# A change to a kernel

A Trainium2 kernel in Tile. Each change is traced through the code before it is run; then its result is given, and at the end why.

## The reference

~~~python
import numpy as np
import jax
import jax.numpy as jnp
def _softmax(x, axis=-1):
    return jax.nn.softmax(x, axis=axis)
def _gelu(x):
    return jax.nn.gelu(x, approximate=True)
def _silu(x):
    return jax.nn.silu(x)
def _sigmoid(x):
    return jax.nn.sigmoid(x)
def _layernorm(x, axis=-1, eps=1e-05):
    m = jnp.mean(x, axis=axis, keepdims=True)
    v = jnp.var(x, axis=axis, keepdims=True)
    return (x - m) / jnp.sqrt(v + eps)
def _scatter_add(tgt, idx, src, axis=0):
    return tgt.at[idx].add(src)
def _segment_sum(src, seg, n):
    return jax.ops.segment_sum(src, seg, n)
kernel_name = 'mk_pixart_seq_d1_seqx_r4_8f379d'
def setup_inputs(seed: int=0):
    np.random.seed(seed)
    _w = jnp.asarray
    def _rec_inputs():
        import jax
        import jax.numpy as jnp
        _rk = jax.random.key(seed)
        x = -0.0003929 + 0.9999 * jax.random.normal(jax.random.fold_in(_rk, 1), (8, 512, 256), jnp.float32)
        _lenS = 512 - jax.random.randint(jax.random.fold_in(_rk, 7), (8,), 0, max(1, 512 // 4) + 1, jnp.int32)
        _lenS2 = 64 - jax.random.randint(jax.random.fold_in(_rk, 8), (8,), 0, max(1, 64 // 4) + 1, jnp.int32)
        cond_1024 = 0.00782532 + 1.00527 * jax.random.normal(jax.random.fold_in(_rk, 11), (8, 256), jnp.float32)
        _ctx_1024P = jax.random.normal(jax.random.fold_in(_rk, 12), (8, 16, 256), jnp.float32)
        _ctx_1024c = jax.random.dirichlet(jax.random.fold_in(_rk, 512), 0.3 * jnp.ones((16,), jnp.float32), (8, 64))
        _ctx_1024t = jnp.einsum('bsk,bkd->bsd', _ctx_1024c, _ctx_1024P)
        _ctx_1024t = _ctx_1024t * jax.lax.rsqrt(jnp.mean(jnp.square(_ctx_1024t)) + 1e-12) * 0.953939
        ctx_1024 = -0.000761806 + 0.999296 * (_ctx_1024t + 0.3 * jax.random.normal(jax.random.fold_in(_rk, 612), (8, 64, 256), jnp.float32))
        return (x, cond_1024, ctx_1024)
    x, cond_1024, ctx_1024 = _rec_inputs()
    def _L0_xcond_setup():
        import jax, jax.numpy as jnp
        import numpy as np
        H = 256
        RH = 2 * H
        E = 3
        B, T, P = (8, 512, 64)
        LN_EPS = 1e-05
        def _layer_norm(x, gamma, beta):
            mu = jnp.mean(x, axis=-1, keepdims=True)
            var = jnp.mean(jnp.square(x - mu), axis=-1, keepdims=True)
            return (x - mu) * jax.lax.rsqrt(var + LN_EPS) * gamma + beta
        key = jax.random.key(seed)
        ks = jax.random.split(key, 24)
        s = lambda fan_in: 1.0 / np.sqrt(fan_in)
        inp = {'mix_hidden_states': jax.random.normal(ks[0], (B, T, H), jnp.float32), 'global_anchor': jax.random.normal(ks[1], (B, H), jnp.float32), 'prototype_bank': jax.random.normal(ks[2], (B, P, H), jnp.float32), 'ln_gamma': jnp.ones((H,), jnp.float32), 'ln_beta': jnp.zeros((H,), jnp.float32), 'Wq': jax.random.normal(ks[3], (H, H), jnp.float32) * s(H), 'Wk': jax.random.normal(ks[4], (H, H), jnp.float32) * s(H), 'Wv': jax.random.normal(ks[5], (H, H), jnp.float32) * s(H), 'router_W': jax.random.normal(ks[6], (3 * H, E), jnp.float32) * s(3 * H), 'router_b': jnp.zeros((E,), jnp.float32), 'e_w1': jax.random.normal(ks[7], (E, 3 * H, RH), jnp.float32) * s(3 * H), 'e_b1': jnp.zeros((E, RH), jnp.float32), 'e_w2': jax.random.normal(ks[8], (E, RH, H), jnp.float32) * s(RH), 'e_b2': jnp.zeros((E, H), jnp.float32), 'gate_w1': jax.random.normal(ks[9], (3 * H, H), jnp.float32) * s(3 * H), 'gate_b1': jnp.zeros((H,), jnp.float32), 'gate_w2': jax.random.normal(ks[10], (H, H), jnp.float32) * s(H), 'gate_b2': jnp.zeros((H,), jnp.float32), 'out_w': jax.random.normal(ks[11], (H, H), jnp.float32) * s(H), 'out_b': jnp.zeros((H,), jnp.float32)}
        return inp
    _L0_xcond_all = _L0_xcond_setup()
    _L0_xcond_in = {k: v for k, v in _L0_xcond_all.items() if k in ('ln_gamma', 'ln_beta', 'Wq', 'Wk', 'Wv', 'router_W', 'router_b', 'e_w1', 'e_b1', 'e_w2', 'e_b2', 'gate_w1', 'gate_b1', 'gate_w2', 'gate_b2', 'out_w', 'out_b')}
    del _L0_xcond_all
    return {'x': x, 'cond_1024': cond_1024, 'ctx_1024': ctx_1024, 'L0_xcond_ln_gamma': _L0_xcond_in['ln_gamma'], 'L0_xcond_ln_beta': _L0_xcond_in['ln_beta'], 'L0_xcond_Wq': _L0_xcond_in['Wq'], 'L0_xcond_Wk': _L0_xcond_in['Wk'], 'L0_xcond_Wv': _L0_xcond_in['Wv'], 'L0_xcond_router_W': _L0_xcond_in['router_W'], 'L0_xcond_router_b': _L0_xcond_in['router_b'], 'L0_xcond_e_w1': _L0_xcond_in['e_w1'], 'L0_xcond_e_b1': _L0_xcond_in['e_b1'], 'L0_xcond_e_w2': _L0_xcond_in['e_w2'], 'L0_xcond_e_b2': _L0_xcond_in['e_b2'], 'L0_xcond_gate_w1': _L0_xcond_in['gate_w1'], 'L0_xcond_gate_b1': _L0_xcond_in['gate_b1'], 'L0_xcond_gate_w2': _L0_xcond_in['gate_w2'], 'L0_xcond_gate_b2': _L0_xcond_in['gate_b2'], 'L0_xcond_out_w': _L0_xcond_in['out_w'], 'L0_xcond_out_b': _L0_xcond_in['out_b']}
def reference(x, cond_1024, ctx_1024, L0_xcond_ln_gamma, L0_xcond_ln_beta, L0_xcond_Wq, L0_xcond_Wk, L0_xcond_Wv, L0_xcond_router_W, L0_xcond_router_b, L0_xcond_e_w1, L0_xcond_e_b1, L0_xcond_e_w2, L0_xcond_e_b2, L0_xcond_gate_w1, L0_xcond_gate_b1, L0_xcond_gate_w2, L0_xcond_gate_b2, L0_xcond_out_w, L0_xcond_out_b):
    import jax
    import jax.numpy as jnp
    def _L0_xcond_ref(mix_hidden_states, global_anchor, prototype_bank, ln_gamma, ln_beta, Wq, Wk, Wv, router_W, router_b, e_w1, e_b1, e_w2, e_b2, gate_w1, gate_b1, gate_w2, gate_b2, out_w, out_b):
        import jax, jax.numpy as jnp
        import numpy as np
        H = 256
        RH = 2 * H
        E = 3
        B, T, P = (8, 512, 64)
        LN_EPS = 1e-05
        def _layer_norm(x, gamma, beta):
            mu = jnp.mean(x, axis=-1, keepdims=True)
            var = jnp.mean(jnp.square(x - mu), axis=-1, keepdims=True)
            return (x - mu) * jax.lax.rsqrt(var + LN_EPS) * gamma + beta
        x = mix_hidden_states
        nx = _layer_norm(x, ln_gamma, ln_beta)
        q = nx @ Wq
        k = prototype_bank @ Wk
        v = prototype_bank @ Wv
        scores = jnp.einsum('bth,bph->btp', q, k) * H ** (-0.5)
        weights = jax.nn.softmax(scores, axis=-1)
        evidence = jnp.einsum('btp,bph->bth', weights, v)
        anchor = jnp.broadcast_to(global_anchor[:, None, :], nx.shape)
        combined = jnp.concatenate([nx, evidence, anchor], axis=-1)
        router_logits = combined @ router_W + router_b
        router_probs = jax.nn.softmax(router_logits, axis=-1)
        h = jax.nn.silu(jnp.einsum('btc,ecr->bter', combined, e_w1) + e_b1)
        expert_out = jnp.einsum('bter,erh->bteh', h, e_w2) + e_b2
        routed = jnp.sum(expert_out * router_probs[..., None], axis=-2)
        g = jax.nn.sigmoid(jax.nn.silu(combined @ gate_w1 + gate_b1) @ gate_w2 + gate_b2)
        refined_delta = g * (routed @ out_w + out_b)
        return x + refined_delta
    x = _L0_xcond_ref(x, cond_1024, ctx_1024, L0_xcond_ln_gamma, L0_xcond_ln_beta, L0_xcond_Wq, L0_xcond_Wk, L0_xcond_Wv, L0_xcond_router_W, L0_xcond_router_b, L0_xcond_e_w1, L0_xcond_e_b1, L0_xcond_e_w2, L0_xcond_e_b2, L0_xcond_gate_w1, L0_xcond_gate_b1, L0_xcond_gate_w2, L0_xcond_gate_b2, L0_xcond_out_w, L0_xcond_out_b)
    return x
_drawn_inputs = setup_inputs
def setup_inputs(seed=0):
    import zlib
    import numpy as np
    out = dict(_drawn_inputs(seed))
    spreads = {'L0_xcond_ln_gamma': (1.0, 0.2),
     'L0_xcond_ln_beta': (0.0, 0.622),
     'L0_xcond_router_b': (0.0, 0.8),
     'L0_xcond_e_b1': (0.0, 0.41),
     'L0_xcond_e_b2': (0.0, 0.1),
     'L0_xcond_gate_b1': (0.0, 0.8),
     'L0_xcond_gate_b2': (0.0, 0.8),
     'L0_xcond_out_b': (0.0, 0.1)}
    factors = {}
    for name, (base, spread) in spreads.items():
        noise = np.random.default_rng([zlib.crc32(name.encode()), seed]).standard_normal(out[name].shape)
        drawn = base * np.exp(spread * noise) if base else spread * noise
        out[name] = jnp.asarray(drawn.astype(out[name].dtype))
    for name, factor in factors.items():
        out[name] = (out[name] * factor).astype(out[name].dtype)
    return out
~~~

## The kernel

This version passes the check below. Parts that the changes do not touch are left out, as marked.

~~~python
from contextlib import ExitStack
import concourse.bass as bass
import concourse.tile as tile
from concourse import mybir
from concourse.masks import make_identity
from concourse._compat import with_exitstack
F32 = mybir.dt.float32
AF = mybir.ActivationFunctionType
ALU = mybir.AluOpType
AX = mybir.AxisListType
PSUM = bass.MemoryType.PSUM
@with_exitstack
# ... lines 13 to 36 left out
):
    nc = tc.nc
    P = 128
    B, T, H = x.shape
    CT = context.shape[1]
    E, C3, RH = e_w1.shape
    KH = H // P
    NT = T // P
    RC = RH // P
    NE = E * RC
# ... lines 47 to 49 left out
    ED = E - 1
    NP = B // 2
    LN_EPS = 1e-5
    SCALE = float(H) ** -0.5
    const = ctx.enter_context(tc.tile_pool(name="const", bufs=1))
    dram = ctx.enter_context(tc.tile_pool(name="dram", bufs=2, space=bass.MemoryType.DRAM))
    setup = ctx.enter_context(tc.tile_pool(name="setup", bufs=2))
    xpool = ctx.enter_context(tc.tile_pool(name="xpool", bufs=2))
    npool = ctx.enter_context(tc.tile_pool(name="npool", bufs=2))
    work = ctx.enter_context(tc.tile_pool(name="work", bufs=2))
# ... lines 60 to 79 left out
    def gpsimd_behind(column):
        nc.gpsimd.tensor_copy(behind_t, column)
# ... lines 82 to 84 left out
    TB = 32
    NH = T // 2
    NJ = NH // TB
# ... lines 88 to 102 left out
    def load_x_blocks(b):
        S["xb", b] = xpool.tile([P, KH, T], F32, tag="xb", name=f"xb_{b}")
# ... lines 105 to 141 left out
    for src, n in (
        (e_b1.rearrange("e (c p) -> (e c) p", p=P), NE),
        (gate_b1.rearrange("(c p) -> c p", p=P), KH),
        (ln_gamma.rearrange("(c p) -> c p", p=P), KH),
        (ln_beta.rearrange("(c p) -> c p", p=P), KH),
        (gate_b2.rearrange("(c p) -> c p", p=P), KH),
# ... lines 148 to 168 left out
    S1, S2, S4 = range(3)
    def load_first(g, part):
        src, n = (e_w1[g], RH) if g < E else (gate_w1, H)
# ... lines 172 to 177 left out
    def load_anchor(g):
        src = e_w1[g] if g < E else gate_w1
        nc.sync.dma_start(wa[g], rows_of(src[anchor, :]))
    def combine(a, sums, add):
        (a11, a12), (a21, a22) = a
        s1, s2, s4 = sums
        add(s1, a21, a22, ALU.add)
        add(s2, s1, a11, ALU.subtract)
        add(a21, a11, a21, ALU.subtract)
        add(s4, a12, s2, ALU.subtract)
# ... lines 188 to 209 left out
    QB = 32
# ... lines 211 to 229 left out
        for _ in range(n):
# ... lines 231 to 298 left out
    def router_anchor():
# ... lines 300 to 309 left out
        dst = rrow.rearrange("e (i j) -> e j i", i=2)
        src = ps[:ED, :B].rearrange("e (j i) -> e j i", i=2)
        nc.scalar.activation(dst, src, AF.Identity, bias=rb_c[:, 0:1])
# ... lines 313 to 345 left out
    def turned(ps, rows_of_k, weights, first):
        for k in range(KH):
            w = weights[:, k, :].rearrange("p (c i f) -> p i c f", i=P // QB, f=QB)
            for i in range(P // QB):
                dst = ps[i * QB : (i + 1) * QB, first : first + weights.shape[2] // (P // QB)]
# ... lines 351 to 364 left out
        blocks = work.tile([P, KH, T], F32, tag="xg", name="ar_blocks", bufs=1)[:, 0, :]
# ... lines 366 to 379 left out
    w2o = const.tile([P, NE, H], F32, tag="w2o", name="w2o")
    w2s = const.tile([P, 3, NE // 2, P], F32, tag="w2s", name="w2s")
    HC = P // 2
    wsub = const.tile([P, 2, 3, E, HC], F32, tag="wsub", name="wsub")
# ... lines 384 to 390 left out
    def load_blocks(dst, src, halved=0):
        for k, plane in enumerate(dst):
            for i in range(P // TB):
                lo = k * P + i * TB
                n = NH if k * (P // TB) + i < halved else T
                for t in range(0, T, n):
                    nc.sync.dma_start(
                        plane[i * TB : (i + 1) * TB, t : t + n].rearrange("r (j c) -> r j c", c=TB),
                        src[t : t + n, lo : lo + TB].rearrange("(j r) c -> r j c", r=TB),
# ... lines 400 to 403 left out
    def load_second(e):
        if e + 1 < E:
            block = xpool.tile([P, KH, RH], F32, tag="xb", name=f"w2_{e}")
            w2[e] = [block[:, k, :] for k in range(KH)]
        else:
            block = wsub.rearrange("p a s e c -> p (a s e c)")
            w2[e] = [block[:, k * RH : (k + 1) * RH] for k in range(KH)]
        load_blocks(w2[e], e_w2[e])
    def transpose_second(u):
        e, i = u // 2, 2 * (u % 2)
        if u == 0:
            w2["T"] = [
                work.tile([P, T], F32, tag="r22", name="w2T_0", bufs=1),
                work.tile([P, 2, NJ, TB], F32, tag="w", name="w2T_1", bufs=1).rearrange(
# ... lines 418 to 420 left out
        for k in range(KH):
            nc.vector.transpose(
                w2["T"][u % 2][:, k * H : (k + 1) * H], w2[e][k][:, i * P : (i + 2) * P]
            )
    def second_layer(u):
        e, i = u // 2, 2 * (u % 2)
        ps = bank((4, 6, 7, 3)[u % 4], f"ps_w2o_{u}")
        for d in range(2):
            for k in range(KH):
                c = k * H + d * P
                nc.tensor.matmul(
                    ps[:, d * H : (d + 1) * H], w2["T"][u % 2][:, c : c + P], ow_sb[:, k, :],
                    start=(k == 0), stop=(k == KH - 1),
                )
        c = e * RC + i
        nc.scalar.copy(w2o[:, c : c + 2, :].rearrange("p c n -> p (c n)"), ps)
        if i:
# ... lines 438 to 481 stand in the diff
        (b11, b12), (b21, b22) = sub_blocks(j, p)
        t1, t2 = S["sub", j][p]
        return {
            1: (a11, b11), 2: (a12, b21), 3: (s4, b22), 4: (a22, b21),
            5: (s1, t1), 6: (s2, t2), 7: (a21, b12),
        }[n]
    def combine_second(e):
        a = w2o[:, e * RC : (e + 1) * RC, :].rearrange("p (q k) (i c) -> p q k i c", k=2, i=2)
        combine(
            [[a[:, :, k, i, :] for k in range(2)] for i in range(2)],
            [w2s[:, s, e * RC // 2 : (e + 1) * RC // 2, :] for s in (S1, S2, S4)],
            nc.gpsimd.tensor_tensor,
        )
    def second_bias():
        nc.vector.tensor_copy(b2o, ar["b2"].rearrange("p (i e) -> p i e", e=QB)[:, :, :E])
        for i in range(KH):
            nc.vector.tensor_scalar(
                b2o[:, i, 1:], b2o[:, i, 1:], b2o[:, i, 0:1], None, ALU.subtract
            )
        nc.vector.tensor_tensor(b2o[:, :, 0], b2o[:, :, 0], ob_c, ALU.add)
    S = {}
    def statistics(b, t0, t1):
        j, i = b // 2, b % 2
        if b % 2 == 0 and t0 == 0:
            S["mv", j] = work.tile([P, 2, NT, nc.vector.BN_AGGR_DIM], F32, tag="mv", name=f"mv_{j}")
            S["sd", j] = work.tile([P, 2, NT], F32, tag="sd", name=f"sd_{j}")
        for t in range(t0, t1):
            st = work.tile([P, nc.vector.BN_STATS_DIM], F32, tag="st", name=f"st_{b}_{t}")
# ... lines 510 to 513 left out
    def normalize(b, t0=0, t1=NT):
        mv, sd = (S[n, b // 2][:, b % 2] for n in ("mv", "sd"))
        if t0 == 0:
            S["rstd", b] = work.tile([P, NT], F32, tag="rstd", name=f"rstd_{b}")
# ... lines 518 to 520 left out
        for t in range(t0, t1):
            nc.vector.tensor_scalar(
                xn[:, t, :], x_sb[b][:, t, :], mv[:, t, 0:1], rstd[:, t : t + 1], ALU.subtract, ALU.mult
            )
        S["xn", b] = xn
    def scale_x(dst, k, src, vector):
        if vector:
            nc.vector.tensor_scalar(
                dst, src, gamma_c[:, k : k + 1], beta_c[:, k : k + 1], ALU.mult, ALU.add
# ... lines 530 to 573 left out
    def regroup_x(b):
        xg = work.tile([P, KH, T], F32, tag="xg", name=f"xg_{b}", bufs=1)
        load_blocks([xg[:, k, :] for k in range(KH)], S["xd", b // 2][b % 2])
        S["xg", b] = xg
    def transpose_blocks(b):
        xg = S.pop(("xg", b))
        nxT = npool.tile([P, KH, T], F32, tag="nxT", name=f"nxT_{b}")
        S["nxT", b] = nxT
        for k in range(KH):
            nc.vector.transpose(nxT[:, k, :], xg[:, k, :])
            scale_x(nxT[:, k, :], k, nxT[:, k, :], False)
    def combine_x(j, engine, ts=range(4)):
        b11, b21, b12, b22 = (S["nxT", 2 * j + i][:, k, :] for i in range(2) for k in range(KH))
        if 0 in ts:
            S["T", j] = work.tile([P, 3, T], F32, tag="T", name=f"T_{j}", bufs=1)
        t1, t2, t4 = (S["T", j][:, i, :] for i in range(3))
        t3 = b12
        for i, (dst, p, q) in enumerate(((t1, b12, b11), (t2, b22, t1), (t3, b22, b12), (t4, b21, t2))):
            if i in ts:
                engine.tensor_tensor(dst, p, q, ALU.subtract)
    def scores(j):
        ps = misc(f"ps_s_{j}")
        for g in range(2):
            for k in range(KH):
                for i, h in SIDES:
                    nc.tensor.matmul(
                        ps[side(i, h), g * NH : (g + 1) * NH],
                        mr[:, k, 2 * j + i, g * TB : (g + 1) * TB],
                        S["nxT", 2 * j + i][:, k, h * NH : (h + 1) * NH],
# ... lines 603 to 606 left out
    def exponents(j):
        ps = S.pop(("ps_s", j))
        w = work.tile([P, 2, NJ, TB], F32, tag="w", name=f"w_{j}", bufs=1)
        S["w", j] = w
        tokens = w.rearrange("p g j c -> p j g c")
        nc.vector.transpose(w.rearrange("p g j c -> p (g j c)"), ps)
        (nc.scalar.copy if j else nc.vector.tensor_copy)(logits(j)[:, 1, :], w[:, 0, :, 0])
        nc.vector.memset(w[:, 0, :, 0], 0.0)
        mx = work.tile([P, NJ], F32, tag="mx", name=f"mx_{j}")
        nc.vector.tensor_reduce(mx, tokens, AX.XY, ALU.max)
        sm = work.tile([P, NJ], F32, tag="sm", name=f"sm_{j}")
        S["sm", j] = sm
        if j == 0:
            nc.vector.tensor_tensor(w, w, by_token(mx), ALU.subtract)
            nc.scalar.activation(w, w, AF.Exp, scale=SCALE)
            return
        nmx = work.tile([P, NJ], F32, tag="nmx", name=f"nmx_{j}")
        nc.vector.tensor_scalar_mul(nmx, mx, -SCALE)
        for t in range(NJ):
            nc.scalar.activation(
                w[:, :, t, :], w[:, :, t, :], AF.Exp, bias=nmx[:, t : t + 1], scale=SCALE,
                accum_out=sm[:, t : t + 1],
            )
    def sum_weights(j):
        nc.vector.tensor_reduce(
            S["sm", j], S["w", j].rearrange("p g j c -> p j g c"), AX.XY, ALU.add
        )
    def by_token(a):
        return a.unsqueeze(1).unsqueeze(3).to_broadcast([P, 2, NJ, TB])
    def softmax(j):
        w, sm = S["w", j], S.pop(("sm", j))
        rs = work.tile([P, NJ], F32, tag="rs", name=f"rs_{j}")
        nc.vector.reciprocal(rs, sm)
        nc.vector.tensor_tensor(w, w, by_token(rs), ALU.mult)
    def turn_weights(j):
        wT, w = work.tile([P, T], F32, tag="wT", name=f"wT_{j}", bufs=1), S["w", j]
        S["wT", j] = wT
        nc.vector.transpose(wT, w.rearrange("p g j c -> p (g j c)"))
        for i, h in SIDES:
            nc.vector.transpose(
                wT[side(i, 1 - h), h * NH : (h + 1) * NH],
                w[side(i, h), 1 - h, :, :].rearrange("p j c -> p (j c)"),
            )
    def evidence_logits(j):
        w, vr = S["w", j], S["vr", j]
        S["le", j] = le = work.tile([P, ED, NJ], F32, tag="le", name=f"le_{j}")
        for e in range(ED):
            pv = work.tile([P, 2, NJ, TB], F32, tag="pv", name=f"pv_{j}_{e}", bufs=1)
            nc.vector.tensor_tensor(
                pv, w, vr[:, e, :, :].unsqueeze(2).to_broadcast([P, 2, NJ, TB]), ALU.mult
# ... lines 657 to 660 left out
    def router_logits(j):
        lg, le = S["lg", j], S.pop(("le", j))
        nc.vector.tensor_tensor(
            lg[:, 1:, :], lg[:, 1:, :], rbias[:, j, :].unsqueeze(2).to_broadcast([P, ED, NJ]), ALU.add
        )
        nc.vector.tensor_tensor(lg[:, 1:, :], le, lg[:, 1:, :], ALU.add)
        mx = work.tile([P, NJ], F32, tag="rmx", name=f"rmx_{j}")
        nc.vector.tensor_reduce(mx, lg.rearrange("p e j -> p j e"), AX.X, ALU.max)
        nc.vector.tensor_tensor(
            lg, lg, mx.unsqueeze(1).to_broadcast([P, E, NJ]), ALU.subtract
        )
    def router_exp(j):
        S["ex", j] = work.tile([P, E, NJ], F32, tag="ex", name=f"ex_{j}")
        nc.scalar.activation(S["ex", j], S.pop(("lg", j)), AF.Exp)
    pr = const.tile([P, TB], F32, tag="pr", name="pr")
    nc.gpsimd.memset(pr, 0.0)
    def router(j):
        ex = S.pop(("ex", j))
        sm = work.tile([P, NJ], F32, tag="rsm", name=f"rsm_{j}")
# ... lines 680 to 686 left out
    def spread_probabilities(j):
# ... lines 688 to 696 left out
        rest = work.tile([P, 2, 2, ED, NH], F32, tag="pb", name=f"pb_{j}", bufs=1)
# ... lines 698 to 705 left out
    def probabilities(j, i, e):
        first, rest = S["pb", j]
        return rest[:, i, :, e - 1, :] if e else by_side(first[i])
    def by_side(flat):
        return flat.rearrange("p (h t) -> p h t", h=2)
    def value_weights(j, g, copy=nc.scalar.copy, whole=True):
        if ("vw", j) not in S and j > JS:
            S["vw", j] = w1[:, KH, :]
        elif ("vw", j) not in S:
            S["vw", j] = work.tile([P, R0 + ED], F32, tag="vw", name=f"vw_{j}", bufs=1)
        n0, n1 = (g * RH, (g + 1) * RH) if g < E else (G0, R0 + ED)
        vw = S["vw", j][:, n0:n1]
# ... lines 718 to 733 left out
    JS = NP - 2
    late_v = {}
    def block_rows(n):
# ... lines 737 to 739 left out
        if n is None:
            (a11, a12), (a21, a22) = v
            s1, s2, s4, s3 = free
# ... lines 743 to 767 left out
    def late_difference(part, n):
        ((b11, b12), (b21, b22)), ts = block_columns(part)
        t1, t2, t4 = (t.rearrange("p k b c -> p k (b c)") if len(t.shape) > 3 else t for t in ts)
        dst, p, m = ((t1, b12, b11), (t2, b22, t1), (b12, b22, b12), (t4, b21, t2))[n]
# ... lines 772 to 774 left out
    def late_product(part, n, ps, start=False):
        ((b11, b12), (b21, b22)), ts = block_columns(part)
        t1, t2, t4 = (t.rearrange("p k b c -> p k (b c)") if len(t.shape) > 3 else t for t in ts)
# ... lines 778 to 812 left out
    U, Z, Y = {}, {}, {}
# ... lines 814 to 816 left out
    def half_product(ps, lhsT, rhs, half, start, ts):
# ... lines 818 to 820 left out
        else:
# ... lines 822 to 826 left out
            group = f"half_{tag}_{finished[tag][1]}"
# ... lines 828 to 833 left out
    def read_bank(ps):
        last_half.pop(ps.name, None)
    def chunk(n, i, d):
# ... lines 837 to 839 left out
        return S["h", i, c // RC][:, c % RC, :]
    def silu(j, n, i, d, src=None):
        c = 2 * GROUPS[n] + d
        h = chunk(n, i, d)
        nc.scalar.activation(
            h, h if src is None else src, AF.Silu, bias=abias[:, c, 2 * j + i : 2 * j + i + 1]
        )
    def add(n, i, d, part):
        h = chunk(n, i, d)
        nc.vector.tensor_tensor(h, h, part, ALU.add)
    def keep_part(n, i, d, part):
        nc.scalar.copy(chunk(n, i, d), part)
    def hidden(j, q, k, i):
        return S["h", i, 2 * q // RC][:, (2 * q + k) % RC, :]
    def nx_factors(j, n, which):
        return nx_operands(j, n, which)[1:]
    def nx_operands(j, n, which):
        q = GROUPS[n]
        c = 2 * q
        A, Bx, T_ = S["nxT", 2 * j], S["nxT", 2 * j + 1], S["T", j]
        def a(k, d):
            return w1[:, k, (c + d) * P : (c + d + 1) * P]
        dst, lhsT, rhs = {
            1: (U, a(0, 0), A[:, 0, :]),
            2: (Y, a(1, 0), A[:, 1, :]),
            3: (Z, ws[:, S4, q, :], Bx[:, 1, :]),
            4: (U, a(1, 1), T_[:, 2, :]),
            5: (Z, ws[:, S1, q, :], T_[:, 0, :]),
            6: (U, ws[:, S2, q, :], T_[:, 1, :]),
            7: (U, a(0, 1), Bx[:, 0, :]),
        }[which]
# ... lines 871 to 876 stand in the diff
            b12 = hidden(j, q, 0, 1)
# ... lines 878 to 884 stand in the diff
            for step in steps.get(point, ()):
                step()
        for i in range(2):
            for k in range(KH):
                S["hg", i, k] = hpool.tile([P, T], F32, tag=f"hg{i}{k}", name=f"hg_{2 * j + i}_{k}")
        U[n], Z[n], Y[n] = (bank(i, f"ps_{u}_{j}_{n}") for i, u in ((0, "u"), (2, "z"), (3, "y")))
        nx_product(j, n, 1, True)
        keep_part(n, 0, 0, U[n])
        run(1)
        nx_product(j, n, 5, True)
# ... lines 895 to 906 left out
    SLOTS = (
        "Y.0 W.0 | vw",
# ... lines 909 to 919 left out
        "P6.2 P6.1 | g2 g3",
# ... lines 921 to 923 left out
        "Y.3 P6.2 | k11.1 nm1.2 nm1.3 xd1 xb0 xg xb1",
        "P7.1 P2.1 | w00.2 k10.2 lg0.0",
        "P5.3 P2.3 | a10.2",
        "P6.3 P7.1 | a00.1 s10.2 a00.3 k11.3",
        "P7.2 V.1 | a11.1 s00.1",
        "P1.4 P6.3 | w10.2 s00.3 w00.1",
        "Y.4 P7.2 | s11.1 w00.3 k10.3",
        "P1.6 P1.4 | a11.2",
# ... lines 932 to 965 left out
    LATE = (
# ... lines 967 to 970 left out
    HOME = {
# ... lines 972 to 1089 left out
    def half_layers(j):
        slots, late, home = (SLOTS, LATE, HOME) if j else (SLOTS_0, LATE_0, HOME_0)
        W = {}
        banks_of = {"U": U, "V": Z, "Y": Y, "Z": Z, "W": W}
        def target(kind, n):
            role = kind[0] if kind[0] != "P" else nx_role(kind)
            dst = banks_of[role]
# ... lines 1097 to 1104 left out
        def half(token, k):
            kind, n = token.split(".")
            n = int(n)
            dst, start = target(kind, n)
# ... lines 1109 to 1205 left out
    TOP, BOTTOM = row_half(0), row_half(1)
    LOW, HIGH = slice(0, NH), slice(NH, T)
# ... lines 1208 to 1223 left out
    def inner_weights(steps):
        wide, narrow = S["wi"]
        add = nc.vector.tensor_tensor
        for p, step in steps:
            a11, a12, a21, a22 = inner_factors(p)
            s1, s4 = wide[TOP, p - 2], wide[BOTTOM, p - 2]
            s2 = narrow[TOP if p == 2 else BOTTOM]
# ... lines 1231 to 1251 left out
    def inner_x(j, steps):
        x2, x3 = (S["nxT", 2 * j + i][:, 1, :] if ("nxT", 2 * j + i) in S else None for i in range(2))
        c1, c2, c3 = S["in"]
        sub = lambda dst, p, q: nc.vector.tensor_tensor(dst, p, q, ALU.subtract)
# ... lines 1256 to 1271 left out
    def inner_product(j, p, m, n):
        x = S["nxT", 2 * j + p - 2][:, 1, :]
        c1, c2, c3 = S["in"]
# ... lines 1275 to 1288 left out
    def last_half_layers(j):
# ... lines 1290 to 1347 left out
        def step(token):
# ... lines 1349 to 1358 left out
            if kind[:2] in ("cA", "ms", "va", "vb"):
# ... lines 1360 to 1365 left out
                elif kind[1] == "a":
                    nc.vector.tensor_tensor(h[:, 1, :], read(key)[:, LOW], h[:, 5, :], ALU.add)
                else:
                    u3 = read(key)[:, LOW].unsqueeze(1).to_broadcast([P, 2, NH])
                    nc.vector.tensor_tensor(h[:, 4:6, :], u3, h[:, 4:6, :], ALU.add)
# ... lines 1371 to 1384 left out
            elif kind[0] == "a":
                role = {"a00": "Y", "a11": "U", "a10": "Z"}[kind]
                add(n, int(kind[1]), int(kind[2]), read(f"{role}.{n}"))
            else:
                i, d = int(kind[1]), int(kind[2])
                src = {"s01": "U"}.get(kind) if not n else {"s00": "Y", "s10": "X", "s01": "U"}.get(kind)
                silu(j, n, i, d, None if src is None else read(f"{src}.{n}"))
        for e in range(E):
            for i in range(2):
                S["h", i, e] = h_tile(i, e, f"h_{2 * j + i}_{e}")
        for token in ORDER_3.split():
            step(token)
        S["late", j] = [lambda t=tokens: [step(x) for x in t.split()] for tokens in LATE_3]
    gate_sums = {}
    def gate_differences(j, steps=range(4)):
        (b11, b12), (b21, b22) = [[S["hg", i, k] for i in range(2)] for k in range(2)]
        if 0 in steps:
            gate_sums[j] = [
                work.tile([P, T], F32, tag=tag, name=f"g_{name}_{j}", bufs=n)
                for name, tag, n in (("t2", "r21", 1), ("t3", "yb", 2), ("t4", "yb", 2))
            ]
        t2, t3, t4 = gate_sums[j]
        todo = ((b12, b12, b11), (t2, b22, b12), (t3, t2, b11), (t4, b21, t2))
        for n in steps:
            dst, p, m = todo[n]
            nc.vector.tensor_tensor(dst, p, m, ALU.subtract)
    SUB_BANKS = ((0, 2, 7), (6, 7, 2), (0, 2, 4))
    def outputs(j, steps):
# ... lines 1413 to 1420 stand in the diff
        hg = [[S["hg", i, k] for i in range(2)] for k in range(2)]
        (b11, b12), (b21, b22) = hg
        gw = [[gw2_sb[:, k, i * P : (i + 1) * P] for k in range(2)] for i in range(2)]
        def scratch_x(tag):
            return work.tile([P, T], F32, tag=tag, name=f"g_{tag}_{j}", bufs=1)
        def gate(k, i, src, part=None):
            if part is not None:
# ... lines 1428 to 1437 stand in the diff
        product(u, gw[0][0], b11, start=True)
        product(z, gw2s[:, S1, :], b12, start=True)
        finish, finish_silu, weigh_last = S.pop(("late", j))
        finish()
        nc.scalar.copy(g1, u)
        nc.scalar.copy(g22, z)
        run("first")
        spares(6, 7, 4)
        product(y, gw[0][1], b21, start=True)
        product(u, gw2s[:, S2, :], t2)
        nc.scalar.copy(g2, u)
        finish_silu()
        gate(0, 0, g1, y)
        run("second")
        product(z, gw2s[:, S4, :], b22)
        gate(0, 1, g2, z)
        run("third")
        run("values")
        product(u, gw[1][0], t3)
# ... lines 1457 to 1462 stand in the diff
            return w2o[:, 2 * q + k, i * P : (i + 1) * P]
        def experts(ps, lhs, k, i, start=False):
            for q in range(NQ):
                product(ps, lhs(q), hidden(j, q, k, i), start=start and q == 0)
        def combo(s):
            return lambda q: w2s[:, s, q, :]
# ... lines 1469 to 1474 stand in the diff
                )
                nc.vector.tensor_tensor(d, p, m, ALU.subtract)
        def bias_sum(role, i, row):
            r = work.tile([P, T], F32, tag=role, name=f"{role}_{j}", bufs=1)
            nc.scalar.activation(
                by_side(r), probabilities(j, row, 1), AF.Identity, bias=b2o[:, i, 0:1],
                scale=b2o[:, i, 1:2],
            )
            for e in range(2, E):
                nc.vector.scalar_tensor_tensor(
                    by_side(r), probabilities(j, row, e), b2o[:, i, e : e + 1], by_side(r), ALU.mult, ALU.add
                )
            return r
        def keep(r, ps):
            nc.vector.tensor_tensor(r, r, ps, ALU.add)
        def store(yb, i, row, ts, queues):
            rows_out = out[2 * j + row, ts, :].rearrange("(j r) c -> r j c", r=TB)
            for m in range(P // TB):
                lo = i * P + m * TB
                queues[m % len(queues)].dma_start(
                    rows_out[:, :, lo : lo + TB],
# ... lines 1496 to 1508 stand in the diff
            yb = work.tile([P, T], F32, tag="yb", name=f"yb_{2 * j + row}_{i}")
            nc.vector.transpose(yb, xb)
            nc.vector.tensor_tensor(r, r, S["hg", row, i], ALU.mult)
            nc.vector.tensor_tensor(r, r, yb, ALU.add)
        def gated(ps, i, row, ts):
            g = S["hg", row, i][:, ts]
            nc.vector.tensor_tensor(g, ps, g, ALU.mult)
            return g
        def finish_late(r, ps, i, row):
            g = gated(ps, i, row, slice(0, T))
# ... lines 1519 to 1528 stand in the diff
                (3, 5): fifth[BOTTOM, HIGH],
                **{(2, n): chains[2][BOTTOM, LOW] for n in (1, 6, 7)},
                **{(3, n): chains[3][TOP, LOW] for n in (1, 6, 7)},
            }
            fresh = {(2, 1), (3, 1), (2, 2), (2, 3), (2, 4), (2, 5), (3, 5)}
            def pair(*which):
                todo = [(home[w], *sub_operands(j, *w), w in fresh) for w in which]
                for e in range(E):
                    for ps, lhs, rhs, first in todo:
                        product(ps, lhs[:, e, :], rhs[e], start=first and e == 0)
            def both(dst):
# ... lines 1540 to 1570 stand in the diff
            bias_sum(f"r{i + 1}{row + 1}", i, row) for i, row in ((0, 0), (1, 1), (0, 1), (1, 0))
        )
        ug = u
        u, y, z = (bank(i, f"ps_{n}2_{j}") for i, n in ((1, "u"), (3, "y"), (5, "z")))
        experts(u, lambda q: a(q, 0, 0), 0, 0, start=True)
        product(ug, gw[1][1], t4)
        gate(1, 0, ug)
        keep(r11, u)
        run("P1")
        experts(z, combo(S1), 0, 1, start=True)
        subtract((0, 1), ((1, 1), (0, 1)))
        keep(r22, z)
        run("P8")
# ... lines 1584 to 1609 stand in the diff
            run("P4")
            return
        def turn_rest(r):
            rest = work.tile([P, 2, NT, P], F32, tag="xg", name="rest", bufs=1)
            for n, part in enumerate((S["hg", 0, 0], r)):
                pt = misc(f"pt_rest_{n}")
                for t in range(NT):
                    ts = slice(t * P, (t + 1) * P)
                    nc.tensor.transpose(pt[:, ts], part[:, ts], ident)
                nc.scalar.copy(rest[:, n, :, :].rearrange("p t c -> p (t c)"), pt)
            return rest
        def token_experts(ps, t):
            for q in range(NQ):
                product(ps, hidden(j, q, 1, 0)[:, t * P : (t + 1) * P], a(q, 0, 1), start=q == 0)
        def finish_rows(y, rest, ps, t, queue):
            nc.vector.tensor_tensor(y, ps, rest[:, 0, t, :], ALU.mult)
            nc.vector.tensor_tensor(y, y, rest[:, 1, t, :], ALU.add)
            queue.dma_start(out[2 * j, t * P : (t + 1) * P, :P], y)
        subtract((0, 1), ((1, 0), (0, 1)))
        experts(z, combo(S4), 1, 1)
        finish_early(r11, 0, 0)
        finish_early(r21, 1, 0)
        finish(r12, z, 0, 1)
        experts(u, lambda q: a(q, 1, 0), 0, 0)
        finish(r22, u, 1, 1)
        rest = turn_rest(r11)
        experts(u, lambda q: a(q, 1, 1), 0, 1)
        tokens = [bank(b, f"ps_tokens_{b}")[:, :P] for b in (2, 0, 5, 3)]
        for t in range(NT):
            token_experts(tokens[t], t)
        finish_late(r21, u, 1, 0)
        y = work.tile([P, NT, P], F32, tag="yb", name="y_rows")
        for t in range(NT):
            finish_rows(y[:, t, :], rest, tokens[t], t, nc.sync if t % 2 else nc.scalar)
    with tc.manual_schedule(engines=None):
        ctx_rows = context.flatten_outer_dims().rearrange("(t p) d -> p t d", p=P)
        for d in range(2):
            half = slice(d * NX // 2, (d + 1) * NX // 2)
# ... lines 1648 to 1650 left out
        for dst, src in late_rows:
            nc.scalar.dma_start(dst, src)
# ... lines 1653 to 1728 left out
        late = []
        for j in range(NP):
            within, between = {}, {}
            def put(where, n, step, *args):
                where.setdefault(n, []).append(lambda: step(*args))
            spares(7, 5)
            if j == 0:
                spares(4, 5, 1)
                copies = []
                def value_product(g):
                    value_weights(0, g, lambda *args: copies.append(args), False)
                def copy_values():
                    nc.scalar.copy(*copies.pop(0))
# ... lines 1742 to 1751 left out
            elif j < JS:
                put(within, 3, value_weights, j, 1, nc.scalar.copy, False)
            elif j == JS:
# ... lines 1755 to 1759 left out
            if j + 1 < NP:
                b0, b1 = 2 * j + 2, 2 * j + 3
                if j + 2 < NP:
                    put(between, "P3", load_x, b0 + 2)
                    put(between, "P3", load_x, b1 + 2)
                else:
                    put(between, "first", inner_weights, ((3, 1), (2, 1), (2, 2), (2, 4)))
                    put(between, "second", inner_weights, ((3, 2), (2, 3)))
                    put(between, "third", inner_weights, ((3, 3), (3, 4)))
                    put(between, "P1", inner_x, j + 1, ("x1",))
                put(between, "begin", transpose_blocks, b0)
                put(between, "gate", regroup_x, b1)
                put(between, "values", value_weights, j + 1, E)
                put(between, "begin", store_router_rows, j + 1)
                put(between, "begin", spread_router_rows, j + 1)
# ... lines 1775 to 1782 stand in the diff
                if j + 1 == JS:
                    put(between, "P6", lambda: late.append(late[2]()))
                put(between, "P6", exponents, j + 1)
                if j + 1 == JS:
# ... lines 1787 to 1793 stand in the diff
                    def late_start():
                        late[:] = late_values(0, (0, 2, 4))
                    put(between, "P1", late_start)
                    put(between, "P5", lambda: late[0]())
                put(between, "P7", softmax, j + 1)
                if j + 1 < JS:
# ... lines 1800 to 1807 stand in the diff
            (half_layers if j + 1 < NP else last_half_layers)(j)
            outputs(j, between)
_INS = ["x", "cond_1024", "ctx_1024"] + [
    "L0_xcond_" + n
    for n in (
        "ln_gamma", "ln_beta", "Wq", "Wk", "Wv", "router_W", "router_b", "e_w1", "e_b1", "e_w2",
        "e_b2", "gate_w1", "gate_b1", "gate_w2", "gate_b2", "out_w", "out_b",
    )
]
_OUTS = [((8, 512, 256), "float32")]
def kernel(**inputs):
# ... lines 1819 to 1825 left out
    for name in _INS:
        a = _np.ascontiguousarray(inputs[name])
        arrays[f"in_{name}_dram"] = a
        args.append(nc.dram_tensor(f"in_{name}_dram", a.shape, _mybir.dt.from_np(a.dtype), kind="ExternalInput").ap())
    for i, (shape, dtype) in enumerate(_OUTS):
        dt = _mybir.dt.from_np(_np.dtype(dtype))
        args.append(nc.dram_tensor(f"out_{i}_dram", shape, dt, kind="ExternalOutput").ap())
# ... lines 1833 to 1837 left out
~~~

## The check

Each version is built for the chip and then run in the instruction-level simulator with its race detector on. The run must end, and the outputs must be finite and agree with the reference within bounds. A version can fail by a data race, a semaphore race, a deadlock, NaN or inf, wrong values, a read of memory that it has not written, or a refusal by the build. The simulator fills memory that was never written with NaN and refuses most reads of bytes that still belong to an earlier tile. Tile gives a tile its slot at its first write; tiles of one tag take their slots in the order in which the code first writes them, while other ready work may be reordered; a deadlock over slots is found when the kernel is built.

## Change 1, to the kernel above

~~~diff
--- before.py
+++ after.py
@@ -438,44 +438,54 @@
             combine_second(e)
         if u == 2 * E - 1:
             for p in (2, 3):
-                combine(sub_weights(p), sub_sums(p), nc.gpsimd.tensor_tensor)
+                combine_sub(p)
+    def combine_sub(p):
+        (a11, a12), (a21, a22) = sub_weights(p)
+        s1, s2, s4 = sub_sums(p)
+        add = nc.gpsimd.tensor_tensor
+        add(s1, a21, a22, ALU.add)
+        add(s2, a11, s1, ALU.subtract)
+        add(a21, a21, a11, ALU.subtract)
+        add(s4, s2, a12, ALU.subtract)
+        nc.gpsimd.tensor_scalar_mul(a11, a11, -1.0)
+    def restore_sub(p):
+        (a11, _), (a21, _) = sub_weights(p)
+        nc.gpsimd.tensor_scalar_mul(a11, a11, -1.0)
+        nc.gpsimd.tensor_tensor(a21, a21, a11, ALU.add)
     def sub_weights(p):
         if p == 3:
             w = w2s[:, S4].rearrange("p (e v) c -> p v e c", v=2)
         else:
-            w = w2o[:, 1::2, (p == 4) * P : (p == 4) * P + P].rearrange("p (e v) c -> p v e c", v=2)
+            w = w2o[:, 1::2, :P].rearrange("p (e v) c -> p v e c", v=2)
         return [[w[:, v, :, i * HC : (i + 1) * HC] for v in range(2)] for i in range(2)]
     def sub_sums(p):
-        return [wsub[:, p == 3, s] for s in (S1, S2, S4)]
+        return [wsub[:, p - 2, s] for s in (S1, S2, S4)]
     def sub_blocks(j, p):
-        k, i = {2: (1, 0), 3: (1, 1), 4: (0, 1)}[p]
+        i = p - 2
         return [
-            [[S["h", i, e][:, 2 * v + k, t * NH : (t + 1) * NH] for e in range(E)] for t in range(2)]
+            [[S["h", i, e][:, 2 * v + 1, t * NH : (t + 1) * NH] for e in range(E)] for t in range(2)]
             for v in range(2)
         ]
     def sub_temps(j):
+        chunks = [S["T", j][:, c // 2, c % 2 * NH : (c % 2 + 1) * NH] for c in range(2 * E)]
         if j == JS:
+            chunks += [S["vw", j][:, c * NH : (c + 1) * NH] for c in range(2 * E)]
             rest = late_v[0][1][2]
-            chunks = [S["vw", j][:, c * NH : (c + 1) * NH] for c in range(7)]
         else:
             tiles = [xpool.tile([P, NT, H], F32, tag="x", name=f"sub_{j}_{n}") for n in range(2)]
-            chunks = [t[:, c, :] for t in tiles for c in range(NT)]
-            rest = None
-        assert NH == H
-        if rest is not None:
-            chunks.append(rest[:, :NH])
-        S["sub", j] = {3: [chunks[:E], chunks[E : 2 * E]]}
-        return chunks[2 * E :]
-    def more_temps(j, chunks):
-        last = work.tile([P, KH, T], F32, tag="xg", name=f"sub_{j}", bufs=1).rearrange("p k t -> p (k t)")
-        chunks = chunks + [last[:, c * NH : (c + 1) * NH] for c in range(4)]
-        S["sub", j][2] = chunks[:E], chunks[E : 2 * E]
+            chunks += [tiles[c // NT][:, c % NT, :] for c in range(2 * E)]
+            rest = tiles[1].rearrange("p t h -> p (t h)")[:, T:]
+        S["sub", j] = {p: [chunks[c : c + E] for c in (2 * E * n, 2 * E * n + E)] for n, p in enumerate((3, 2))}
+        S["sub rest", j] = rest
     def sub_step(j, p, n):
         (b11, b12), (b21, b22) = sub_blocks(j, p)
         t1, t2 = S["sub", j][p]
-        dst, a, b = {1: (t1, b12, b11), 2: (t2, b22, t1), 3: (b12, b22, b12), 4: (b21, b21, t2)}[n]
+        dst, src = {0: (t1, b12), 1: (t1, b11), 5: (t2, b22), 2: (t2, t1), 3: (b12, b22), 4: (b21, t2)}[n]
         for e in range(E):
-            nc.gpsimd.tensor_tensor(dst[e], a[e], b[e], ALU.subtract)
+            if n in (0, 5):
+                nc.sync.dma_start(dst[e], src[e])
+            else:
+                nc.gpsimd.dma_start(dst[e], src[e], accum_op=ALU.add)
     def sub_operands(j, p, n):
         (a11, a12), (a21, a22) = sub_weights(p)
         s1, s2, s4 = sub_sums(p)
@@ -871,6 +881,8 @@
         return dst.get(n), lhsT, rhs
     def nx_product(j, n, which, start=False):
         product(*nx_operands(j, n, which), start=start)
+    def turned_signs(j, k):
+        return k == 1 and j < NP - 1
     def weigh_chunk(j, m, i, d):
         q = GROUPS[m]
         if d is None:
@@ -878,7 +890,15 @@
             nc.vector.tensor_tensor(b12, b12, hidden(j, q, 0, 0), ALU.subtract)
         else:
             h = by_side(hidden(j, q, d, i))
-            nc.vector.tensor_tensor(h, h, probabilities(j, i, 2 * q // RC), ALU.mult)
+            p = probabilities(j, i, 2 * q // RC)
+            if not turned_signs(j, d):
+                nc.vector.tensor_tensor(h, h, p, ALU.mult)
+                return
+            for t in range(2):
+                if t == q % 2:
+                    nc.vector.scalar_tensor_tensor(h[:, t, :], h[:, t, :], -1.0, p[:, t, :], ALU.mult, ALU.mult)
+                else:
+                    nc.vector.tensor_tensor(h[:, t, :], h[:, t, :], p[:, t, :], ALU.mult)
     def gate_layer(j, steps):
         n = 0
         def run(point):
@@ -1413,8 +1433,11 @@
         last = j == NP - 1
         if last:
             for p in (2, 3):
-                (a11, _), (a21, _) = sub_weights(p)
-                nc.gpsimd.tensor_tensor(a21, a11, a21, ALU.subtract)
+                restore_sub(p)
+        else:
+            sub_temps(j)
+            for n in (0, 5, 1, 2):
+                sub_step(j, 3, n)
         def run(point):
             for step in steps.get(point, ()):
                 step()
@@ -1428,10 +1451,6 @@
                 nc.vector.tensor_tensor(hg[k][i], src, part, ALU.add)
                 src = hg[k][i]
             nc.scalar.activation(hg[k][i], src, AF.Sigmoid, bias=gb2_c[:, k : k + 1])
-        if not last:
-            chunks = sub_temps(j)
-            for n in (1, 2):
-                sub_step(j, 3, n)
         t2, t3, t4 = gate_sums.pop(j)
         g1, g2, g22 = scratch_x("r11"), scratch_x("r12"), scratch_x("r22")
         u, z, y = (bank(i, f"ps_g{n}_{j}") for n, i in (("u", 0), ("z", 2), ("y", 4)))
@@ -1457,6 +1476,9 @@
         gate(1, 1, g22, u)
         run("begin")
         weigh_last()
+        if not last:
+            for n in (0, 5, 1, 2):
+                sub_step(j, 2, n)
         run("gate")
         NQ = NE // 2
         def a(q, i, k):
@@ -1469,6 +1491,17 @@
         def subtract(dst, other):
             (k, i), (k2, i2), (k3, i3) = dst, *other
             for e in range(E):
+                if turned_signs(j, k2):
+                    d, p, m = (
+                        [
+                            S["h", ii, e].rearrange("p c (h t) -> p (c h) t", h=2)[:, at, :]
+                            for at in (slice(2 * kk + 1, 2 * kk + 5, 3), slice(2 * kk, 2 * kk + 6, 5))
+                        ]
+                        for kk, ii in ((k, i), (k2, i2), (k3, i3))
+                    )
+                    nc.vector.tensor_tensor(d[0], p[0], m[0], ALU.subtract)
+                    nc.vector.scalar_tensor_tensor(d[1], p[1], -1.0, m[1], ALU.mult, ALU.subtract)
+                    continue
                 d, p, m = (
                     S["h", ii, e].rearrange("p (q k) t -> p q k t", k=2)[:, :, kk, :]
                     for kk, ii in ((k, i), (k2, i2), (k3, i3))
@@ -1496,13 +1529,11 @@
                     yb[m * TB : (m + 1) * TB, ts].rearrange("r (j c) -> r j c", c=TB),
                 )
         def finish(r, ps, i, row):
+            yb = work.tile([P, T], F32, tag="yb", name=f"yb_{2 * j + row}_{i}")
             nc.vector.tensor_tensor(r, r, ps, ALU.add)
-            finish_sum(r, i, row)
-        def finish_sum(r, i, row):
-            yb = work.tile([P, T], F32, tag="yb", name=f"yb_{2 * j + row}_{i}")
             nc.vector.tensor_tensor(r, r, S["hg", row, i], ALU.mult)
             nc.vector.transpose(yb, r)
-            nc.gpsimd.tensor_tensor(yb, yb, S["xb", 2 * j + row][:, i, :], ALU.add)
+            nc.gpsimd.dma_start(yb, S["xb", 2 * j + row][:, i, :], accum_op=ALU.add)
             store(yb, i, row, slice(0, T), (nc.sync,))
         def finish_early(r, i, row):
             xb = S["xb", 2 * j + row][:, i, :]
@@ -1519,10 +1550,11 @@
             nc.vector.tensor_tensor(r, r, g, ALU.add)
             nc.vector.transpose(g, r)
             store(g, i, row, slice(0, T), (nc.scalar, nc.sync))
-        def split_products(r2, r3, y, z):
+        def split_products(r2, r3, u2, y, z):
             chains = {p: bank(b, f"ps_sub{p}_{j}") for p, b in zip((2, 3), SUB_BANKS[j])}
             fifth = bank(SUB_BANKS[j][2], f"ps_sub5_{j}")
-            g2, g3, rest = (hidden(j, q, 0, 0) for q in range(3))
+            tile_ = work.tile([P, KH, T], F32, tag="xg", name=f"sub_g_{j}", bufs=1)
+            g2, g3, rest = tile_[:, 0, :], tile_[:, 1, :], S["sub rest", j]
             home = {
                 (2, 2): y[TOP, LOW], (2, 3): y[TOP, HIGH], (2, 4): y[BOTTOM, LOW], (2, 5): y[BOTTOM, HIGH],
                 (3, 2): z[TOP, LOW], (3, 3): z[TOP, HIGH], (3, 4): z[BOTTOM, LOW],
@@ -1540,31 +1572,31 @@
                 return dst.rearrange("p (h t) -> p h t", h=2)
             def twice(src):
                 return src.unsqueeze(1).to_broadcast([HC, 2, NH])
-            u2, u3 = home[2, 1], home[3, 1]
+            c2, c3 = home[2, 1], home[3, 1]
             add = nc.vector.tensor_tensor
             pair((2, 5), (2, 2))
             nc.scalar.copy(rest[TOP, LOW], home[2, 5])
             sub_step(j, 2, 4)
             pair((2, 1), (3, 2))
-            nc.scalar.copy(g2[TOP, LOW], u2)
+            nc.scalar.copy(g2[TOP, LOW], c2)
             sub_step(j, 3, 4)
-            finish_sum(r22, 1, 1)
             pair((3, 5), (3, 1))
-            nc.scalar.copy(g3[TOP, LOW], u3)
+            nc.scalar.copy(g3[TOP, LOW], c3)
+            keep(r3, u2)
             pair((2, 6), (2, 3))
-            nc.scalar.copy(g2[TOP, HIGH], u2)
+            nc.scalar.copy(g2[TOP, HIGH], c2)
             nc.scalar.copy(rest[BOTTOM, HIGH], home[3, 5])
             nc.scalar.copy(rest[TOP, HIGH], home[3, 5])
             add(r2[TOP, HIGH], r2[TOP, HIGH], rest[TOP, LOW], ALU.add)
-            pair((2, 4), (3, 6))
-            nc.scalar.copy(g3[TOP, HIGH], u3)
+            pair((2, 7), (3, 6))
+            nc.scalar.copy(g3[TOP, HIGH], c3)
             add(r3[:, HIGH], r3[:, HIGH], rest[:, HIGH], ALU.add)
-            add(r2, r2, y, ALU.add)
-            pair((2, 7), (3, 3))
-            nc.scalar.copy(both(g2[BOTTOM, :]), twice(u2))
+            nc.scalar.copy(both(g2[BOTTOM, :]), twice(c2))
+            pair((2, 4), (3, 3))
+            add(r2, r2, g2, ALU.add)
             pair((3, 4), (3, 7))
-            nc.scalar.copy(both(g3[BOTTOM, :]), twice(u3))
-            finish(r2, g2, 0, 0)
+            nc.scalar.copy(both(g3[BOTTOM, :]), twice(c3))
+            finish(r2, y, 0, 0)
             add(r3, r3, z, ALU.add)
             finish(r3, g3, 0, 1)
         r11, r22, r12, r21 = (
@@ -1584,26 +1616,22 @@
         subtract((0, 0), ((0, 1), (0, 0)))
         run("P5")
         if not last:
-            more_temps(j, chunks)
-            for n in (1, 2):
-                sub_step(j, 2, n)
             sub_step(j, 3, 3)
         experts(u, combo(S2), 0, 1)
         if last:
             keep(r12, u)
+            gpsimd_behind(r12[:, 0:1])
         else:
             u2 = work.tile([P, T], F32, tag="yb", name=f"u2_{j}")
             nc.scalar.copy(u2, u)
-        gpsimd_behind((r12 if last else u2)[:, 0:1])
+            subtract((0, 1), ((1, 0), (0, 1)))
+            sub_step(j, 2, 3)
         run("P6")
         if not last:
-            subtract((0, 1), ((1, 0), (0, 1)))
-            sub_step(j, 2, 3)
+            split_products(r11, r12, u2, y, z)
             experts(u, lambda q: a(q, 1, 0), 0, 0)
-            keep(r22, u)
+            finish(r22, u, 1, 1)
             run("P7")
-            keep(r12, u2)
-            split_products(r11, r12, y, z)
             run("P3")
             experts(u, lambda q: a(q, 1, 1), 0, 1)
             finish(r21, u, 1, 0)
@@ -1775,8 +1803,7 @@
                 put(between, "P8", transpose_blocks, b1)
                 if j == JS:
                     put(between, "P8", inner_x, j + 1, ("x4",))
-                    put(between, "P5", inner_x, j + 1, ("d1", "d2", "d3", "d4"))
-                    put(between, "P6", inner_x, j + 1, ("x2", "x3"))
+                    put(between, "P5", inner_x, j + 1, ("d1", "d2", "d3", "d4", "x2", "x3"))
                 if j + 1 == JS:
                     put(between, "P6", lambda: late[1]())
                 put(between, "P6", scores, j + 1)
@@ -1787,7 +1814,8 @@
                     put(between, "P6", lambda: late.pop()())
                     for n in range(4):
                         put(between, "P6", late_difference, 1, n)
-                put(between, "P6", combine_x, j + 1, nc.gpsimd)
+                    put(between, "P6", lambda: late[3]())
+                put(between, "P7", combine_x, j + 1, nc.gpsimd)
                 if j + 1 < JS:
                     put(between, "P6", value_weights, j + 1, 2)
                 elif j + 1 == JS:
@@ -1800,8 +1828,6 @@
                     put(between, "P7", value_weights, j + 1, 0)
                 put(between, "P7", evidence_logits, j + 1)
                 put(between, "P7", router_logits, j + 1)
-                if j + 1 == JS:
-                    put(between, "P7", lambda: late[3]())
                 put(between, "P3", turn_weights, j + 1)
                 put(between, "P3", router_exp, j + 1)
             gate_layer(j, within)
~~~

### Trace

1. The hunks in order.
 - `combine_sub(p)` replaces `combine` on the sub-weights of p = 2, 3. It touches `wsub`, `w2o[:, 1::2, :P]` and `w2s[:, S4]`. `restore_sub` undoes `a11` and `a21`.
 - `sub_weights`, `sub_sums` and `sub_blocks` drop the p == 4 case.
 - `sub_temps` takes its chunks from `S["T", j]`, the two `x`-tag tiles, or `vw`. `more_temps` goes.
 - `sub_step` becomes sync copies (0, 5) and gpsimd accumulating DMAs (1, 2, 3, 4).
 - `turned_signs` and `weigh_chunk` store some half-chunks of k = 1 negated when j < NP - 1.
 - `outputs` issues the p = 3 steps 0, 5, 1 and 2 at its start and the p = 2 steps 0, 5, 1 and 2 after `weigh_last()`.
 - `subtract` gets a split form for negated blocks.
 - `finish` adds x by an accumulating DMA into `yb`.
 - `split_products` takes g2, g3 from an `xg` tile and `rest` from `S["sub rest", j]`, with the pairs reordered.
 - The schedule moves `combine_x` to P7, `late[3]` to P6, and inner_x x2, x3 to P5.

2. Signs stored by `weigh_chunk`. `hidden(j, q, 1, i)` is chunk (2q+1)%4, so with q = 2e + v it is chunk 2v+1. The line `if t == q % 2` multiplies by -1. For q = 0 the half t = 0 is negated; for q = 1, t = 1; for q = 5 (e = 2, v = 1), t = 1. `sub_blocks` builds rows over v and columns over t, so stored b11 = -B11 and stored b22 = -B22, while b12 and b21 keep their signs.

3. Does the split `subtract` pick the same halves? Index in `(c h)` is 2c + h = 4v + 2k + h. For k = 1, `slice(3, 7, 3)` gives 3 and 6, that is (v0, h1) and (v1, h0), the unnegated ones. `slice(2, 8, 5)` gives 2 and 7, the negated ones, computed as p·(-1) - m. For k = 0 they are 1, 4 and 0, 5, all inside 8. The signs and bounds hold. Where k2 = 0, the old branch runs and nothing there is negated.

4. `sub_step` as additions.
 - Step 0, then 1: t1 = B12 + (-B11) = T1.
 - Step 5, then 2: t2 = -B22 + T1 = -T2, with T2 = B22 - T1.
 - Step 3: b12 = B12 - B22 = -T3, with T3 = B22 - B12.
 - Step 4: b21 = B21 - T2, the same value as the old `(b21, b21, t2)`.

 `b22` is never a destination, so it stays -B22.

5. Which weights must change sign? From `sub_operands`:
 - product 1 `(a11, b11)` needs -A11;
 - product 3 `(s4, b22)` needs -S4;
 - product 6 `(s2, t2)` needs -S2;
 - product 7 `(a21, b12)` needs -S3;
 - products 2, 4 and 5 keep their signs.

 The old `combine` defines S1 = A21 + A22, S2 = S1 - A11, S3 = A11 - A21, S4 = A12 - S2.

6. `combine_sub` against that list.
 - `add(s1, a21, a22, ALU.add)` gives S1.
 - `add(s2, a11, s1, ALU.subtract)` gives A11 - S1 = -S2, as needed.
 - `add(a21, a21, a11, ALU.subtract)` gives A21 - A11 = -S3, as needed.
 - `tensor_scalar_mul(a11, a11, -1.0)` gives -A11, as needed.
 - `add(s4, s2, a12, ALU.subtract)` reads the s2 just written, which holds -S2, so s4 = -S2 - A12.

 The needed value is -S4 = S2 - A12. These differ by 2·S2.

7. Could another sign absorb it? Product 3 goes to `home[2, 3] = y[TOP, HIGH]` and `home[3, 3] = z[TOP, HIGH]`, and those banks are simply added into r2 and r3. Numerically, with scalars A11 = 1, A12 = 2, A21 = 3, A22 = 4: S1 = 7, S2 = 6, S4 = -4. The code gives s2 = -6 and s4 = -6 - 2 = -8, where +4 is needed. Take B = [[1, 1], [1, 1]]: T1 = 0, T2 = 1. The top right is M1 + M6 + M5 + M3 = 1 + (-6)(-1) + 0 + (-8)(-1) = 15. The true A11·B12 + A12·B22 is 3. So the top-right block is wrong for both p = 2 and p = 3, in every pair with j < NP - 1. The weights are random, so S2 is not small, and the routed output is multiplied by a gate and added to x. The error is finite and of the size of the expert output itself.

8. Does anything stop the run earlier? Accumulating DMAs go out on `nc.gpsimd`, and the Trainium skill's DMA page makes accumulation a SWDGE-only feature. All operands are float32 in SBUF, [128, 256] or [128, 512], with partitions on dim 0. That page also warns that an accumulate beside another access of its bytes must wait for the earlier DMA's semaphore. Copy 0 then accumulate 1 write `t1`, and 2 reads it; these are accesses through tiles, whose semaphores Tile generates. Each source differs from its destination.

9. Temporaries.
 - `S["T", j]` is [P, 3, 512], giving six 256-wide chunks. Its next tile, from `combine_x(j + 1)`, is now put at P7, and `run("P7")` follows `split_products`, so the old contents have been used.
 - For j < JS, `tiles` supply six chunks, and `rest` is columns 512 to 1023 of the second, not overlapping chunks 4 and 5.
 - For j == JS, `vw` gives 6·256 = 1536 columns, fewer than the old 1792. `rest = late_v[0][1][2]` is now used to column 512 where it was used to 256; its defining lines are left out, so its width cannot be closed here.

10. Reads before writes in `split_products`. g2 and g3 are written at TOP LOW, TOP HIGH and BOTTOM before `add(r2, r2, g2, ...)` and `finish(r3, g3, ...)`. `rest[:, HIGH]` is written by both `home[3, 5]` copies before its read. Pair (2, 7) comes before the `twice(c2)` copy, and (2, 4) before `finish(r2, y, 0, 0)`. `u2` is read by `keep(r3, u2)` before the next `yb` tile is taken in `finish`. `subtract((0, 1), ((1, 0), (0, 1)))` reads k = 1, i = 0 before `sub_step(j, 2, 3)` changes b12. These close.

11. Last pair. `restore_sub` gives a11 = A11 and a21 = (A21 - A11) + A11 = A21, and `turned_signs` is false there, so that pair is unharmed. Pairs 0 to 2 are not.

12. Weighing. The s4 sign is certain on every schedule and yields finite wrong outputs. The unseen width of `rest` at j == JS is only a possible earlier stop, and the slot moves show no cycle in the printed lines. The forecast is wrong values.

Verdict before the run: it gives wrong values (chance of passing: 4 in 100).

### Result

The version gave wrong values.

~~~text
output 0 (8, 512, 256): relative error 1.911e-01 (under 2e-2 is asked for); farthest at (3, 313, 49): 4.124693870544434 for -0.8188291788101196
~~~

## Trying a fix

Steps 6 and 7 found it. The element at (3, 313, 49), 4.12 for -0.82, is pair 1, row 1, token at least 256 and feature below 64: the [TOP, HIGH] block of p = 3, where step 7 places product 3. A repair must form s4 from positive S2, then negate s2.

~~~diff
--- before.py
+++ after.py
@@ -445,7 +445,8 @@
         add = nc.gpsimd.tensor_tensor
         add(s1, a21, a22, ALU.add)
-        add(s2, a11, s1, ALU.subtract)
+        add(s2, s1, a11, ALU.subtract)
         add(a21, a21, a11, ALU.subtract)
         add(s4, s2, a12, ALU.subtract)
+        nc.gpsimd.tensor_scalar_mul(s2, s2, -1.0)
         nc.gpsimd.tensor_scalar_mul(a11, a11, -1.0)
     def restore_sub(p):
~~~

With S2 in s2, s4 becomes S2 - A12 = -S4; the added scaling then leaves -S2 for product 6. All seven products carry matching signs. No tile or byte is added, and the last pair reads neither s2 nor s4 in its printed lines. The remaining risk is a second wrong value hidden by the first, such as a late reader of S["T", j] or the width of rest at j == JS in left-out lines; a pass is more likely. Chance of passing: 86 in 100.

The patched version passed the check.

The run confirms that the reordered sums and the extra scaling of `s2` cure the fault; the patched version was not run on a chip. It gives up no part of the change and adds one Pool instruction per p. "A repair must form s4 from positive S2" is too strong: adding `a12` to the -S2 in `s2` gives S4, and negating that gives -S4 as well.

## Why change 1 failed

The deciding rule is the code's own algebra: a sum that is already negated must not feed a later sum that expects it unnegated. Before the change, `combine` left +S2 in `s2`, and `add(s4, a12, s2, ALU.subtract)` read it with the sign it needed, over data stored unnegated. A chip would compute the same wrong sums, since the error is in the instructions themselves.

The trace in hindsight. Steps 5 and 6 decided it, and step 7's example recounts to 15 against 3.

Step 9 left one doubt, the width of `rest` at j == JS, because its defining lines are left out. The failing run met no such stop and the patched version passed, so in the check it was not a fault. Step 12's remark on slot moves was traced only for the `T` and `yb` tiles, in steps 9 and 10; both runs ended, so no deadlock arose.

To carry over. When a change stores some of the data negated and turns the signs of precombined weights to match, write down the sign each product needs, then evaluate the chained sums in order, checking that each one reads its operands with the sign it expects.
